# A change to a kernel

A Trainium2 kernel in Tile for eight cores. Each change is traced through the code before it is run; then its result is given, and at the end why.

## The inputs

From the reference program:

~~~python
kernel_name = 'mk_adj_preln_d4_adj_r2_d4028e'
~~~

The reference program's inputs, by name, type and shape, before any split over the cores:

~~~text
x: bfloat16 [3327, 256]
adj: bfloat16 [3327, 3327]
L0_gnn_W: bfloat16 [256, 256]
L0_gnn_a: bfloat16 [512, 1]
L0_gnn_wtrans: bfloat16 [512, 256]
L1_gnn_W: bfloat16 [256, 256]
L1_gnn_b: bfloat16 [256]
L2_gnn_weight: bfloat16 [256, 256]
L3_gnn_t: bfloat16 [1]
L3_gnn_weight: bfloat16 [256, 256]
~~~

## The kernel

This version passes the check below.

~~~python
from contextlib import ExitStack
from concourse import bass, mybir
from concourse.masks import make_identity
ALU = mybir.AluOpType
ACT = mybir.ActivationFunctionType
AX = mybir.AxisListType
BF = mybir.dt.bfloat16
F32 = mybir.dt.float32
I32 = mybir.dt.int32
N = 3327
D = 256
OWN = 416
NT = 4
SZ = [112, 112, 96, 96]
OFF = [0, 112, 224, 320]
KN = [7, 7, 6, 6]
K0 = [0, 7, 14, 20]
NK = 26
TAIL = 16
SH = 2
RING = 6
PW = 416 + SH
EPS = 1e-5
GROUPS = [list(range(8))]
def input_shard_spec():
    return {}
def kernel(tc, ins, outs):
    nc = tc.nc
    x, adj, out = ins["x"], ins["adj"], outs[0]
    with (
        tc.sbuf_pool(name="sb", bufs=1) as sb,
        tc.sbuf_pool(name="wk", bufs=2) as wk,
        tc.psum_pool(name="ps", bufs=1) as ps,
    ):
        def acc_tile(t, shape, dt, nm):
            return ps.tile(shape, dt, name=nm, tag=f"acc{t}")
        def z_tile(shape, dt, nm):
            return ps.tile(shape, dt, name=nm, tag="z", bufs=2)
        def m_tile(shape, dt, nm):
            return ps.tile(shape, dt, name=nm, tag="m", bufs=2)
        def load_rows(eng, pid, dst, src, f, t):
            body = bass.AP(src, 0, [[NK * f, 128], [f, NK - 1], [1, f]])
            kn = KN[t] - (t == 3)
            rows = body[bass.ds(pid * 16, 16), K0[t]:K0[t] + kn, :].rearrange("p a f -> a p f")
            eng.dma_start(out=dst[0:16 * kn, t, 0:f], in_=rows)
            if t == 3:
                tail = bass.AP(src, (NK - 1) * f, [[NK * f, 127], [1, f]])
                last = (pid * OWN + (OWN - 1)) % N
                eng.dma_start(out=dst[80:95, t, 0:f], in_=tail[bass.ds(pid * 16, 15), :])
                eng.dma_start(out=dst[95:96, t, 0:f], in_=src[bass.ds(last, 1), :])
        front = ExitStack()
        front.enter_context(tc.manual_schedule())
        W0 = sb.tile([128, 2, D], BF, name="W0")
        abc = sb.tile([128, 2, D], BF, name="abc")
        xin = sb.tile([128, NT, D], BF, name="xin")
        A = sb.tile([128, NT, 3328], BF, name="A")
        idf = sb.tile([128, 128], F32, name="idf")
        idb = sb.tile([128, 128], BF, name="idb")
        epst = sb.tile([128, 1], F32, name="epst")
        m1t = sb.tile([128, 1], F32, name="m1t")
        onesW = sb.tile([128, 34], BF, name="onesW")
        onesA, onesR = onesW[:, 2:34], onesW[:, 0:32]
        U2B = sb.tile([128, NK, 32], BF, name="U2B")
        sel = sb.tile([128, 3], F32, name="sel")
        mv = sb.tile([128, NT, 2], F32, name="mv")
        wh1 = sb.tile([128, NT], F32, name="wh1")
        T = sb.tile([128, NK, OWN], BF, name="T")
        PM = sb.tile([128, 2 * NK + RING, PW], BF, name="PM")
        MP, MM = PM[:, 0:NK], PM[:, NK:2 * NK]
        PX = sb.tile([128, NK + RING, OWN], BF, name="PX")
        rxA = sb.tile([128, NK, D + 2], BF, name="rxA")
        rxB = sb.tile([128, NK, D], BF, name="rxB")
        hM = sb.tile([128, NK, D], BF, name="hM")
        warm = hM[:, 0:2, :].rearrange("p k f -> p (k f)")
        nc.vector.memset(warm, 0.0)
        nc.gpsimd.memset(A[:, 0, N:N + 1], 0.0)
        nc.scalar.dma_start(out=W0[:], in_=ins["L0_gnn_W"][:, :].rearrange("(b p) f -> p b f", p=128))
        nc.scalar.dma_start(out=abc[:], in_=ins["L0_gnn_a"][:, :].rearrange("(w f) o -> (o w) f", w=2).partition_broadcast(128))
        pid_s = nc.sync.partition_id()
        pid_a = nc.scalar.partition_id()
        pid_g = nc.gpsimd.partition_id()
        load_rows(nc.sync, pid_s, xin, x, D, 0)
        load_rows(nc.sync, pid_s, A, adj, N, 0)
        load_rows(nc.gpsimd, pid_g, xin, x, D, 1)
        load_rows(nc.scalar, pid_a, xin, x, D, 2)
        load_rows(nc.gpsimd, pid_g, xin, x, D, 3)
        nc.gpsimd.memset(A[:, 1:NT, N:N + 1], 0.0)
        for t in range(1, NT):
            load_rows(nc.sync, pid_s, A, adj, N, t)
        nc.scalar.preload_act_table_set("natural_log_exp_and_others")
        def keep_warm(n, src, w):
            for _ in range(n):
                nc.tensor.matmul(w[:], lhsT=src[:, 0:128], rhs=src, start=True, stop=True)
        keep_warm(11, warm[:, 0:416], z_tile([128, 416], F32, "warmup"))
        make_identity(nc, idf[:])
        nc.vector.memset(epst[:], EPS)
        nc.vector.memset(m1t[:], -1.0)
        nc.vector.memset(onesW[:], 0.0)
        nc.vector.memset(onesW[:, 2:3], 1.0)
        nc.vector.memset(mv[:], 1.0)
        nc.gpsimd.memset(wh1[:], 0.0)
        nc.gpsimd.memset(U2B[:], 0.0)
        nc.gpsimd.memset(MP[:, :, 0:1], 1.0)
        nc.gpsimd.memset(MP[:, :, 1:2], 0.0)
        nc.gpsimd.affine_select(out=MP[:, NK - 1, 0:1], in_=MP[:, NK - 1, 0:1], compare_op=ALU.is_ge, fill=0.0, base=126, pattern=[[0, 1]], channel_multiplier=-1)
        class Exchange:
            def __init__(self, dst, w):
                self.dst, self.w = dst, w
                self.es = ExitStack()
                self.cc = self.es.enter_context(tc.collective(replica_groups=GROUPS, shared_outs=[dst[:]], sems=NT))
                self.inc = [0] * NT
            def view(self, t):
                return self.dst[:, K0[t]:K0[t] + KN[t], 0:self.w]
            def send(self, t, src):
                self.inc[t] = self.cc.remote_dma_broadcast_einops(
                    self.view(t), src[:SZ[t], 0:self.w], remote_sem=self.cc.sems[t],
                    repeat="R (a p) f -> S (R p) a f", sizes={"p": 16})
            def wait(self, t):
                self.cc.wait_inc(self.cc.sems[t], self.inc[t], acquire=[self.view(t)])
            def close(self):
                self.es.close()
        def cols(t):
            return slice(SH + OFF[t], SH + OFF[t] + SZ[t])
        trs = {}
        def transposes(t, tj, tag):
            s = SZ[t]
            At = A[:s, t, :].rearrange("i (P k) -> i k P", k=NK)
            alloc = {"z": z_tile, "m": m_tile}.get(tag) or (lambda *a: acc_tile(tag, *a))
            pt = alloc([128, KN[tj], s], BF, f"tr{t}_{tj}")
            for a in range(KN[tj]):
                nc.tensor.matmul(pt[:, a, :], lhsT=At[:, K0[tj] + a, :], rhs=idb[:s, :s], is_transpose=True, start=True, stop=True)
            trs[t, tj] = pt
        def evac(t, tj, act=False):
            dst = T[:, K0[tj]:K0[tj] + KN[tj], OFF[t]:OFF[t] + SZ[t]]
            if act:
                nc.scalar.copy(dst, trs[t, tj][:])
            else:
                nc.vector.tensor_copy(dst, trs[t, tj][:])
        def mask(t, tj, eng=None):
            ks = slice(K0[tj], K0[tj] + KN[tj])
            (eng or nc.vector).tensor_scalar(out=MP[:, ks, cols(t)], in0=T[:, ks, OFF[t]:OFF[t] + SZ[t]], scalar1=0.0, scalar2=None, op0=ALU.is_gt)
        def strip_sum(pd, c, first, final, ones, src):
            nc.tensor.matmul(pd[32 * c:32 * c + 32, :], lhsT=ones, rhs=src, start=first, stop=final, tile_position=(0, 32 * c), skip_group_check=True)
        def stat(t):
            st = wk.tile([128, 6], F32, name="st")
            nc.vector.bn_stats(out=st[:SZ[t]], in_=xin[:SZ[t], t, :])
            nc.vector.bn_aggr(out=mv[:SZ[t], t, :], in_=st[:SZ[t]])
        lnv = sb.tile([128, NT], F32, name="lnv")
        rstd = sb.tile([128, NT], F32, name="rstd")
        nmr = sb.tile([128, NT], F32, name="nmr")
        mine0 = sb.tile([128, NT, D + 2], BF, name="mine0")
        own2 = sb.tile([128, NT], F32, name="own2")
        wab = sb.tile([128, 2, D], F32, name="wab")
        def inv_std(p):
            nc.scalar.activation(out=lnv[:, p], in_=mv[:, p, 1], func=ACT.Ln, bias=epst[:])
            nc.scalar.activation(out=rstd[:, p], in_=lnv[:, p], func=ACT.Exp, scale=-0.5)
        def shift(p):
            nc.vector.scalar_tensor_tensor(out=nmr[:, p], in0=mv[:, p, 0], scalar=-1.0, in1=rstd[:, p], op0=ALU.mult, op1=ALU.mult)
        def h0(t):
            s = SZ[t]
            nc.scalar.activation(out=mine0[:s, t, 0:D], in_=xin[:s, t, :], func=ACT.Relu, scale=rstd[:s, t:t + 1], bias=nmr[:s, t:t + 1])
        def dot(t, w, out):
            s = SZ[t]
            junk = wk.tile([128, D], F32, name="junk")
            nc.vector.tensor_tensor_reduce(out=junk[:s], in0=mine0[:s, t, 0:D], in1=wab[:s, w, :], scale=1.0, scalar=0.0, op0=ALU.mult, op1=ALU.add, accum_out=out[:s, t:t + 1])
        def split(p, s):
            hi, lo = mine0[:s, p, D], mine0[:s, p, D + 1]
            nc.vector.tensor_copy(hi, own2[:s, p])
            nc.vector.tensor_tensor(out=lo, in0=own2[:s, p], in1=hi, op=ALU.subtract)
        LO, HI = slice(0, 2), slice(2, 4)
        ex = Exchange(rxA, D + 2)
        wac = sb.tile([128, 2, 2], F32, name="wac")
        for b in range(2):
            for w in range(2):
                junk = wk.tile([128, D], F32, name="junk")
                nc.vector.tensor_tensor_reduce(out=junk[:], in0=W0[:, b, :], in1=abc[:, w, :], scale=1.0, scalar=0.0, op0=ALU.mult, op1=ALU.add, accum_out=wac[:, b, w:w + 1])
        nc.vector.tensor_copy(idb[:], idf[:])
        pws = {}
        for w in (1, 0):
            pws[w] = m_tile([128, D], F32, "pw")
            for b in range(2):
                nc.tensor.matmul(pws[w][:, b * 128:(b + 1) * 128], lhsT=wac[:, b, w:w + 1].to_broadcast([128, 128]), rhs=idf[:], start=True, stop=True)
        wacb = sb.tile([128, 2, 2], BF, name="wacb")
        nc.vector.tensor_copy(wacb[:], wac[:])
        def norms():
            for w in range(2):
                for b in range(2):
                    wcol = wacb[:, b, w:w + 1]
                    nc.tensor.matmul(pn[:, w:w + 1], lhsT=wcol.to_broadcast([128, 128]), rhs=wcol, start=(w == 0 and b == 0), stop=(b == 1), skip_group_check=True)
        pn = z_tile([128, 2], F32, "pn")
        nrm = sb.tile([128, 2], F32, name="nrm")
        lim = sb.tile([128, 1], F32, name="lim")
        fast = sb.tile([128, 1], F32, name="fast")
        sc = sb.tile([128, 1], F32, name="sc")
        fl = sb.tile([1, 1], I32, name="fl")
        xr = sb.tile([128, NT, D], F32, name="xr")
        Wt = sb.tile([128, 4, D], BF, name="Wt")
        w1bc = sb.tile([128, OWN], F32, name="w1bc")
        rho = sb.tile([128, OWN], BF, name="rho")
        def own_scores(t):
            s = SZ[t]
            nc.tensor.matmul(pb[:, OFF[t]:OFF[t] + s], lhsT=wh1[:s, t:t + 1].to_broadcast([s, 128]), rhs=idf[:s, :s], start=True, stop=True)
        norms()
        for tj in range(4):
            transposes(0, tj, tj)
        stat(0), stat(1)
        inv_std(LO)
        shift(LO)
        stat(2)
        nc.scalar.copy(wab[:, 1, :], pws[1][:])
        h0(0)
        stat(3)
        h0(1)
        inv_std(HI)
        nc.scalar.copy(wab[:, 0, :], pws[0][:])
        dot(0, 1, own2)
        shift(HI)
        h0(2), h0(3)
        dot(1, 1, own2)
        split(LO, 112)
        ex.send(0, mine0[:, 0])
        ex.send(1, mine0[:, 1])
        evac(0, 0, True)
        transposes(1, 0, "z")
        transposes(1, 1, "z")
        dot(0, 0, wh1)
        dot(1, 0, wh1)
        pb = m_tile([128, OWN], F32, "pb")
        own_scores(0)
        own_scores(1)
        nc.vector.tensor_copy(nrm[:], pn[:])
        nc.vector.scalar_tensor_tensor(out=lim[:], in0=nrm[:, 0:1], scalar=0.64, in1=nrm[:, 1:2], op0=ALU.mult, op1=ALU.add)
        nc.vector.tensor_scalar(out=fast[:], in0=lim[:], scalar1=9.4, scalar2=None, op0=ALU.is_le)
        dot(2, 0, wh1)
        nc.vector.tensor_scalar(out=fl[:], in0=fast[0:1], scalar1=0.5, scalar2=None, op0=ALU.is_lt)
        nc.vector.tensor_scalar(out=sc[:], in0=fast[:], scalar1=-0.2, scalar2=None, op0=ALU.mult)
        dot(3, 0, wh1)
        own_scores(2)
        own_scores(3)
        dot(2, 1, own2)
        dot(3, 1, own2)
        split(HI, 96)
        mask(0, 0, nc.gpsimd)
        ex.send(2, mine0[:, 2])
        ex.send(3, mine0[:, 3])
        nc.gpsimd.memset(Wt[:, 0, 0:2], 0.0)
        evac(0, 1, True)
        transposes(2, 0, 0)
        transposes(2, 1, 1)
        evac(1, 1, True)
        nc.scalar.activation(out=rho[:], in_=pb[:], func=ACT.Exp, scale=0.8)
        nc.scalar.copy(w1bc[:], pb[:])
        evac(0, 2, True)
        evac(0, 3, True)
        evac(1, 0)
        mask(1, 0)
        evac(2, 0)
        mask(2, 0)
        transposes(3, 0, "m")
        evac(2, 1, True)
        evac(3, 0)
        mask(3, 0)
        for t in range(NT):
            ex.wait(t)
        ex.close()
        flag = nc.values_load(fl[0:1, 0:1], min_val=0, max_val=1)
        with tc.If(flag > 0):
            Ef = rxB[:].rearrange("p k f -> p (k f)").bitcast(F32)
            Xf = hM[:].rearrange("p k f -> p (k f)").bitcast(F32)
            X = Xf.rearrange("p (P k) -> p P k", k=NK)
            E3 = Ef.rearrange("p (k P) -> p k P", k=NK)
            wh2s = sb.tile([128, NK], F32, name="wh2s")
            ext = sb.tile([128, 2, NT], F32, name="ext")
            top = sb.tile([128, 2, NT], F32, name="top")
            nc.vector.tensor_tensor(out=wh2s[:], in0=rxA[:, :, D], in1=rxA[:, :, D + 1], op=ALU.add)
            nc.vector.tensor_tensor(out=E3, in0=idf[:].unsqueeze(1).to_broadcast([128, NK, 128]), in1=wh2s[:].unsqueeze(2).to_broadcast([128, NK, 128]), op=ALU.mult)
            for k in range(0, NK, 4):
                n = min(4, NK - k)
                pz = acc_tile(k // 4 % 2, [128, 4, 128], F32, "pz")
                nc.tensor.matmul(pz[:, 0:n, :].rearrange("p k P -> p (k P)"), lhsT=m1t[:].to_broadcast([128, 128]), rhs=Ef[:, 128 * k:128 * (k + n)], start=True, stop=True)
                nc.scalar.activation(out=X[:, :, k:k + n].rearrange("p P k -> p k P"), in_=pz[:, 0:n, :], func=ACT.Copy, scale=-1.0)
            nc.vector.memset(ext[:], 0.0)
            for t in range(NT):
                s = SZ[t]
                for w in range(2):
                    nc.vector.tensor_scalar(out=Ef[:s], in0=A[:s, t, :], scalar1=0.0, scalar2=1.0, op0=ALU.is_gt, op1=ALU.subtract)
                    nc.vector.scalar_tensor_tensor(out=Ef[:s], in0=Ef[:s], scalar=1e30, in1=Xf[:s], op0=ALU.mult, op1=(ALU.add, ALU.subtract)[w])
                    nc.vector.tensor_reduce(out=ext[:s, w, t:t + 1], in_=Ef[:s], axis=AX.X, op=ALU.max)
            for w in range(2):
                nc.vector.tensor_tensor(out=ext[:, w], in0=wh1[:], in1=ext[:, w], op=(ALU.add, ALU.subtract)[w])
                nc.vector.scalar_tensor_tensor(out=top[:, w], in0=ext[:, w], scalar=0.2, in1=ext[:, w], op0=ALU.mult, op1=ALU.max)
            pts = []
            for w in range(2):
                pt = acc_tile(2 + w, [128, OWN], F32, "pt")
                for t in range(NT):
                    s = SZ[t]
                    nc.tensor.matmul(pt[:, OFF[t]:OFF[t] + s], lhsT=top[:s, w, t:t + 1].to_broadcast([s, 128]), rhs=idf[:s, :s], start=True, stop=True)
                pts.append(pt)
            for k in range(0, NK, 8):
                n = min(8, NK - k)
                full = [128, n, OWN]
                Eg = Ef[:, 0:n * OWN].rearrange("p (k i) -> p k i", i=OWN)
                Xg = Xf[:, 0:n * OWN].rearrange("p (k i) -> p k i", i=OWN)
                nc.vector.tensor_tensor(out=Eg, in0=w1bc[:].unsqueeze(1).to_broadcast(full), in1=wh2s[:, k:k + n].unsqueeze(2).to_broadcast(full), op=ALU.add)
                nc.vector.scalar_tensor_tensor(out=Eg, in0=Eg, scalar=0.2, in1=Eg, op0=ALU.mult, op1=ALU.max)
                for w, dst in ((0, PX[:, k:k + n, :]), (1, MM[:, k:k + n, SH:])):
                    nc.vector.tensor_tensor(out=Xg, in0=Eg, in1=pts[w][:].unsqueeze(1).to_broadcast(full), op=ALU.subtract)
                    nc.vector.tensor_scalar(out=Xg, in0=Xg, scalar1=(1.0, -1.0)[w], scalar2=0.0, op0=ALU.mult, op1=ALU.min)
                    nc.scalar.activation(out=dst, in_=Xg, func=ACT.Exp)
        nc.sync.dma_start(out=Wt[:], in_=ins["L0_gnn_wtrans"][:, :].rearrange("(b p) f -> p b f", p=128))
        W1 = sb.tile([128, 2, D], BF, name="W1")
        nc.sync.dma_start(out=W1[:], in_=ins["L1_gnn_W"][:, :].rearrange("(b p) f -> p b f", p=128))
        W2r = sb.tile([128, 2, D], BF, name="W2r")
        nc.sync.dma_start(out=W2r[:], in_=ins["L2_gnn_weight"][:, :].rearrange("(b p) f -> p b f", p=128))
        W3 = sb.tile([128, 2, D], BF, name="W3")
        nc.sync.dma_start(out=W3[:], in_=ins["L3_gnn_weight"][:, :].rearrange("(b p) f -> p b f", p=128))
        b1 = sb.tile([128, D], BF, name="b1")
        nc.sync.dma_start(out=b1[:], in_=ins["L1_gnn_b"][:].unsqueeze(0).partition_broadcast(128))
        tsb = sb.tile([128, 1], BF, name="tsb")
        nc.sync.dma_start(out=tsb[:], in_=ins["L3_gnn_t"][:].unsqueeze(0).partition_broadcast(128))
        def spread(pd):
            ds = [wk.tile([128, 224], F32, name=f"ds{h}", bufs=1) for h in range(2)]
            nc.vector.tensor_copy(ds[0][:], pd[:, 0:224])
            nc.scalar.copy(ds[1][:, 0:192], pd[:, 224:OWN])
            return ds
        def to_columns(ds):
            pr = m_tile([128, NT, 3], F32, "pr")
            for t in range(NT):
                o = OFF[t] % 224
                nc.tensor.matmul(pr[:SZ[t], t, :], lhsT=ds[t // 2][:, o:o + SZ[t]], rhs=sel[:], start=True, stop=True)
            return pr
        def collect(pr, res):
            nc.vector.tensor_copy(res[:112, 0:2, :], pr[:112, 0:2, :])
            nc.vector.tensor_copy(res[:96, 2:4, :], pr[:96, 2:4, :])
        dsum = sb.tile([128, NT, 3], F32, name="dsum")
        dis = sb.tile([128, NT], F32, name="dis")
        lnd = sb.tile([128, NT], F32, name="lnd")
        neg = sb.tile([128, NT], F32, name="neg")
        rec = sb.tile([128, NT, 2], F32, name="rec")
        emp = sb.tile([128, NT], F32, name="emp")
        sg2 = sb.tile([128, 2, D], BF, name="sg2")
        W2 = sb.tile([128, 2, D], BF, name="W2")
        Wd = sb.tile([128, 2, D], BF, name="Wd")
        ts = sb.tile([128, 1], F32, name="ts")
        omt = sb.tile([128, 1], F32, name="omt")
        cb = sb.tile([128, D], BF, name="cb")
        nc.gpsimd.memset(dsum[:], 1.0)
        accs = [acc_tile(t, [128, 4, SZ[t] + (SH if t == 0 else 0)], F32, f"y{t}") for t in range(NT)]
        Y0 = [SH, 0, 0, 0]
        def att(k, t):
            s = SZ[t]
            for sg, P, h in ((0, MP, rxA), (1, MM, hM)):
                lo = 0 if (t == 0 and sg == 0) else Y0[t]
                for b in range(2):
                    nc.tensor.matmul(accs[t][:, 2 * sg + b, lo:Y0[t] + s], lhsT=h[:, k, b * 128:(b + 1) * 128], rhs=P[:, k, SH + OFF[t] - Y0[t] + lo:SH + OFF[t] + s], start=(k == 0 and b == 0 and sg == 0), stop=(k == NK - 1), skip_group_check=True)
        wh2 = sb.tile([128, NK], F32, name="wh2")
        nw2 = sb.tile([128, NK], F32, name="nw2")
        v1 = sb.tile([128, NK], F32, name="v1")
        v2 = sb.tile([128, NK], F32, name="v2")
        u2 = sb.tile([128, NK], F32, name="u2")
        def factors(ks):
            nc.vector.tensor_tensor(out=wh2[:, ks], in0=rxA[:, ks, D], in1=rxA[:, ks, D + 1], op=ALU.add)
            nc.vector.tensor_scalar(out=nw2[:, ks], in0=wh2[:, ks], scalar1=-0.8, scalar2=None, op0=ALU.mult)
            nc.scalar.activation(out=v1[:, ks], in_=wh2[:, ks], func=ACT.Exp)
            nc.scalar.activation(out=v2[:, ks], in_=wh2[:, ks], func=ACT.Exp, scale=0.2)
            if ks.start == 0:
                scores(0)
                positive(0), positive(1)
            nc.scalar.activation(out=u2[:, ks], in_=wh2[:, ks], func=ACT.Exp, scale=sc[:])
            nc.gpsimd.tensor_copy(U2B[:, ks, 1], u2[:, ks])
        def scores(k0):
            for k in (k0, k0 + 1):
                nc.scalar.activation(out=PM[:, 2 * NK + k % RING, SH:], in_=w1bc[:], func=ACT.Exp, scale=-0.8, bias=nw2[:, k:k + 1])
        def scaled(k0):
            for k in (k0, k0 + 1):
                if k % 3 == 2 and k > 6:
                    nc.scalar.activation(out=hM[:, k, :], in_=rxA[:, k, 0:D], func=ACT.Copy, scale=u2[:, k:k + 1])
                else:
                    nc.gpsimd.tensor_scalar(out=hM[:, k, :], in0=rxA[:, k, 0:D], scalar1=u2[:, k:k + 1], scalar2=None, op0=ALU.mult)
        def positive(k):
            nc.vector.tensor_scalar(out=PX[:, NK + k % RING, :], in0=rho[:], scalar1=v1[:, k:k + 1], scalar2=v2[:, k:k + 1], op0=ALU.mult, op1=ALU.max)
        def row_sums(k0):
            for d in range(2):
                strip_sum(pdd, d, False, k0 == NK - 2, onesA, MP[:, k0 + d, SH:])
            for d in range(2):
                strip_sum(pdd, 2 + d, False, k0 == NK - 2, U2B[:, k0 + d, :], MM[:, k0 + d, SH:])
        def degrees(ks):
            for k in ks:
                strip_sum(pdd, k % 4, False, False, onesR, T[:, k, :])
        transposes(3, 1, "z")
        transposes(1, 2, "z")
        transposes(2, 2, "m")
        pdd = m_tile([128, OWN], F32, "pdd")
        keep_warm(4, T[:, 0, :], pdd)
        for k in range(7):
            strip_sum(pdd, k % 4, k < 4, False, onesR, T[:, k, :])
        factors(slice(0, 7))
        late = {2: ((0, 1), (1, 1)), 4: ((2, 1), (3, 1)), 8: ((2, 2),), 10: ((3, 2),), 14: ((2, 3), (3, 3))}
        pool = {0: (0, 2), 4: (1, 2), 8: (0, 3), 12: (1, 3)}
        back = {0: ((3, 1),), 2: ((1, 2), (2, 2)), 6: ((3, 2),), 8: ((1, 3),), 10: ((2, 3),), 12: ((3, 3),)}
        forth = {2: ((3, 2),), 4: ((1, 3),), 6: ((2, 3),), 8: ((3, 3),)}
        for k0 in range(0, NK, 2):
            kk, slot = slice(k0, k0 + 2), k0 % RING
            nc.vector.tensor_tensor(out=MM[:, kk, SH:], in0=PM[:, bass.ds(flag * (k0 - NK - slot) + (2 * NK + slot), 2), SH:], in1=MP[:, kk, SH:], op=ALU.min)
            if k0 == 0:
                scaled(0)
            if k0 + 2 < NK:
                scores(k0 + 2)
                scaled(k0 + 2)
                if k0 > 0:
                    positive(k0 + 2), positive(k0 + 3)
            nc.vector.tensor_tensor(out=MP[:, kk, SH:], in0=PX[:, bass.ds(flag * (k0 - NK - slot) + (NK + slot), 2), :], in1=MP[:, kk, SH:], op=ALU.mult)
            if k0 == 0:
                positive(2), positive(3)
                factors(slice(7, NK))
            for t, tj in late.get(k0, ()):
                mask(t, tj)
            if k0 in pool:
                mask(*pool[k0], nc.gpsimd)
            for p in back.get(k0, ()):
                evac(*p, True)
            for k in (k0, k0 + 1):
                for t in range(NT if k0 < NK - TAIL else 2):
                    att(k, t)
            for p in forth.get(k0, ()):
                transposes(*p, "z")
            row_sums(k0)
            if k0 in (8, 10, 12, 14):
                degrees(range(7 + (k0 - 8) * 19 // 8, 7 + (k0 - 6) * 19 // 8))
            if k0 == 16:
                nc.scalar.mul(Wt[:, 2:4, :], Wt[:, 2:4, :], -1.0)
                nc.vector.tensor_tensor(out=Wd[:], in0=Wt[:, 0:2, :], in1=Wt[:, 2:4, :], op=ALU.add)
                nc.vector.tensor_reduce(out=sel[:], in_=idf[:].rearrange("p (c m) -> p m c", m=32)[:, 0:3, :], axis=AX.X, op=ALU.add)
            if k0 == 18:
                nc.scalar.activation(out=sg2[:], in_=W2r[:], func=ACT.Sign)
            if k0 == 20:
                pw2 = z_tile([128, 2, D], BF, "pw2")
                for ob in range(2):
                    for db in range(2):
                        nc.tensor.matmul(pw2[:, db, ob * 128:(ob + 1) * 128], lhsT=sg2[:, ob, db * 128:(db + 1) * 128], rhs=idb[:], is_transpose=True, start=True, stop=True)
            if k0 == 22:
                nc.scalar.copy(W2[:], pw2[:])
        for t in range(NT):
            nc.gpsimd.tensor_scalar(out=xr[:SZ[t], t, :], in0=xin[:SZ[t], t, :], scalar1=1.0, scalar2=None, op0=ALU.subtract)
        nc.gpsimd.tensor_copy(ts[:], tsb[:])
        nc.gpsimd.tensor_scalar(out=omt[:], in0=ts[:], scalar1=-1.0, scalar2=1.0, op0=ALU.mult, op1=ALU.add)
        def stats(t):
            s = SZ[t]
            st = wk.tile([128, 6], F32, name="st")
            nc.vector.bn_stats(out=st[:s], in_=xr[:s, t, :])
            nc.vector.bn_aggr(out=mv[:s, t, :], in_=st[:s])
        def inv_norm(t, bias):
            s = SZ[t]
            lv = wk.tile([128, 2], F32, name="lv", bufs=4)
            nc.scalar.activation(out=lv[:s, 0:1], in_=mv[:s, t, 1:2], func=ACT.Ln, bias=epst[:s])
            kw = {} if bias is None else {"bias": bias}
            nc.scalar.activation(out=lv[:s, 1:2], in_=lv[:s, 0:1], func=ACT.Exp, scale=-0.5, **kw)
            return lv[:s, 1:2]
        def centre(t, eng):
            s = SZ[t]
            q = wk.tile([128, D], F32, name="q")
            eng.tensor_scalar(out=q[:s], in0=xr[:s, t, :], scalar1=mv[:s, t, 0:1], scalar2=0.0, op0=ALU.subtract, op1=ALU.max)
            return q
        def scale_to(t, q, r, dst):
            nc.vector.tensor_scalar(out=dst, in0=q[:SZ[t]], scalar1=r, scalar2=None, op0=ALU.mult)
        def outgoing(nm):
            return wk.tile([128, D], BF, name=nm, tag="mine", bufs=8)
        class Layer:
            def __init__(self, nm, rx, apart=False):
                self.ac = []
                for t in range(NT):
                    a = acc_tile(t, [128, 2, 112], F32, f"{nm}{t}")
                    b = m_tile([128, 112], F32, f"{nm}{t}b") if apart and t == 3 else a[:, 1]
                    self.ac.append((a[:, 0], b, a))
                self.rx, self.seen, self.yt = rx, set(), {}
            def passes(self, tj, *tiles, halves=((0, 1),), part=slice(None)):
                for ti in tiles:
                    s = SZ[ti]
                    for bs in halves:
                        for k in range(K0[tj], K0[tj] + KN[tj])[part]:
                            for b in bs:
                                bank = ti, b if self.ac[ti][1].tensor is not self.ac[ti][0].tensor else 0
                                nc.tensor.matmul(self.ac[ti][b][:, :s], lhsT=self.rx[:, k, b * 128:(b + 1) * 128], rhs=T[:, k, OFF[ti]:OFF[ti] + s], start=(bank not in self.seen), stop=(k == NK - 1), skip_group_check=True)
                                self.seen.add(bank)
            def take(self, t, by=None):
                s = SZ[t]
                if by is None or t < 3:
                    yt = wk.tile([128, 4, 112], BF, name="yt")
                    nc.scalar.activation(out=yt[:, 0:2, :s], in_=self.ac[t][2][:, :, :s], func=ACT.Copy, scale=1.0 if by is None else by)
                    self.yt[t] = yt[:, 0], yt[:, 1]
                else:
                    ya = wk.tile([128, 112], BF, name="ya")
                    yb = wk.tile([128, 112], BF, name="yb")
                    nc.scalar.activation(out=ya[:, :s], in_=self.ac[t][0][:, :s], func=ACT.Copy, scale=by)
                    nc.vector.tensor_scalar(out=yb[:, :s], in0=self.ac[t][1][:, :s], scalar1=by, scalar2=None, op0=ALU.mult)
                    self.yt[t] = ya, yb
            def project(self, t, W, z=None):
                s = SZ[t]
                first = z is None
                z = z_tile([128, D], F32, "z") if first else z
                for b in range(2):
                    nc.tensor.matmul(z[:s, :], lhsT=self.yt[t][b][:, :s], rhs=W[:, b, :], start=(first and b == 0), stop=(b == 1), skip_group_check=True)
                return z
        zs, yts, us, ezs, lvs, dgs, sts, qs = {}, {}, {}, {}, {}, {}, {}, {}
        def tail0(t, ks):
            for k in ks:
                att(k, t)
        def take0(t):
            s, y0 = SZ[t], Y0[t]
            yt = wk.tile([128, 4, 112], BF, name="yt")
            if t == 0:
                nc.scalar.copy(yt[:, 2:4, :s], accs[t][:, 2:4, y0:y0 + s])
                nc.vector.tensor_copy(yt[:, 0:2, :s], accs[t][:, 0:2, y0:y0 + s])
            else:
                nc.scalar.copy(yt[:, :, :s], accs[t][:, :, y0:y0 + s])
            yts[t] = yt
        def project0(t):
            s, yt = SZ[t], yts[t]
            z = z_tile([128, 2, D], F32, "z0")
            for sg in (1, 0):
                for b in range(2):
                    nc.tensor.matmul(z[:s, sg, :], lhsT=yt[:, 2 * sg + b, :s], rhs=Wt[:, 2 * sg + b, :], start=(b == 0 and sg == 1), stop=(b == 1 and sg == 1), skip_group_check=True)
            zs[t] = z
        def add_mean(t):
            s = SZ[t]
            nc.tensor.matmul(zs[t][:s, 0, :], lhsT=dgs[t][:s, :s], rhs=cb[:s, :], start=False, stop=True, skip_group_check=True)
        def shift0(t):
            s = SZ[t]
            u = wk.tile([128, D], F32, name="u", tag="u")
            nc.scalar.activation(out=u[:s], in_=zs[t][:s, 0, :], func=ACT.Identity, scale=rec[:s, t, 0:1], bias=1.0)
            us[t] = u
        def weigh0(t):
            s = SZ[t]
            nc.vector.scalar_tensor_tensor(out=us[t][:s], in0=zs[t][:s, 1, :], scalar=rec[:s, t, 1:2], in1=us[t][:s], op0=ALU.mult, op1=ALU.add)
        def exp0(t):
            s = SZ[t]
            ez = wk.tile([128, D], F32, name="ez")
            nc.scalar.activation(out=ez[:s], in_=us[t][:s], func=ACT.Exp, bias=m1t[:s])
            ezs[t] = ez
        def elu0(t):
            s, u = SZ[t], us[t]
            nc.vector.scalar_tensor_tensor(out=u[:s], in0=ezs[t][:s], scalar=1.0, in1=u[:s], op0=ALU.min, op1=ALU.max)
        def add0(t):
            s, u = SZ[t], us[t]
            nc.vector.tensor_tensor(out=xr[:s, t, :], in0=u[:s], in1=xr[:s, t, :], op=ALU.add)
        def bn0(t):
            sts[t] = wk.tile([128, 6], F32, name="st")
            nc.vector.bn_stats(out=sts[t][:SZ[t]], in_=xr[:SZ[t], t, :])
        def aggr0(t):
            s = SZ[t]
            nc.vector.bn_aggr(out=mv[:s, t, :], in_=sts[t][:s])
            lvs[t] = inv_norm(t, lnd[:s, t:t + 1])
        def centre0(t):
            qs[t] = centre(t, nc.vector)
        def final0(t):
            m = outgoing("mine1")
            scale_to(t, qs[t], lvs[t], m[:SZ[t], :])
            ex.send(t, m)
        ex = Exchange(rxB, D)
        ds = spread(pdd)
        hm = wk.tile([128, 2], BF, name="hm")
        nc.vector.tensor_scalar(out=hm[:], in0=accs[0][:, 0:2, 0], scalar1=1.0 / N, scalar2=None, op0=ALU.mult)
        take0(0)
        tail = [range(k, k + 4) for k in range(NK - TAIL, NK, 4)]
        tail0(2, tail[0][:2])
        prd = to_columns(ds)
        project0(0)
        collect(prd, dsum)
        nc.vector.tensor_scalar(out=emp[:], in0=dsum[:, :, 0], scalar1=0.0, scalar2=None, op0=ALU.is_equal)
        nc.vector.scalar_tensor_tensor(out=rec[:], in0=dsum[:, :, 0:2], scalar=0.0, in1=dsum[:, :, 0:2], op0=ALU.is_equal, op1=ALU.add)
        for t in range(NT):
            s = SZ[t]
            dgs[t] = wk.tile([128, 112], BF, name="dg", bufs=4)
            (nc.gpsimd if t else nc.vector).tensor_scalar(out=dgs[t][:s, :s], in0=idb[:s, :s], scalar1=emp[:s, t:t + 1], scalar2=None, op0=ALU.mult)
        nc.vector.reciprocal(rec[:], rec[:])
        pc = m_tile([128, D], F32, "pc")
        for b in range(2):
            nc.tensor.matmul(pc[:], lhsT=hm[:, b:b + 1].to_broadcast([128, 128]), rhs=Wd[:, b, :], start=(b == 0), stop=(b == 1))
        nc.scalar.copy(cb[:], pc[:])
        take0(1)
        tail0(2, tail[0][2:])
        add_mean(0)
        tail0(2, tail[1])
        project0(1)
        shift0(0)
        nc.vector.tensor_scalar(out=lnd[:], in0=dsum[:, :, 2], scalar1=1e-30, scalar2=None, op0=ALU.max)
        nc.vector.tensor_scalar(out=neg[:], in0=dsum[:, :, 2], scalar1=0.0, scalar2=-1e30, op0=ALU.is_le, op1=ALU.mult)
        weigh0(0)
        add_mean(1)
        tail0(2, tail[2])
        tail0(2, tail[3])
        exp0(0)
        shift0(1)
        nc.scalar.activation(out=lnd[:], in_=lnd[:], func=ACT.Ln)
        elu0(0)
        weigh0(1)
        add0(0)
        exp0(1)
        bn0(0)
        nc.vector.scalar_tensor_tensor(out=lnd[:], in0=lnd[:], scalar=-0.5, in1=neg[:], op0=ALU.mult, op1=ALU.add)
        take0(2)
        tail0(3, tail[0])
        aggr0(0)
        elu0(1)
        centre0(0)
        add0(1)
        final0(0)
        project0(2)
        add_mean(2)
        for ks in tail[1:]:
            tail0(3, ks)
        bn0(1)
        shift0(2)
        aggr0(1)
        centre0(1)
        weigh0(2)
        final0(1)
        exp0(2)
        elu0(2)
        take0(3)
        add0(2)
        bn0(2)
        ex.wait(0)
        a1 = Layer("a1", rxB)
        a1.passes(0, 0, part=slice(0, 4))
        project0(3)
        add_mean(3)
        a1.passes(0, 0, part=slice(4, 7))
        shift0(3)
        aggr0(2)
        centre0(2)
        weigh0(3)
        exp0(3)
        final0(2)
        elu0(3)
        add0(3)
        bn0(3)
        aggr0(3)
        centre0(3)
        final0(3)
        nc.scalar.activation(out=dis[:], in_=lnd[:], func=ACT.Exp)
        for t in range(1, NT):
            ex.wait(t)
        ex.close()
        ex1 = Exchange(rxA, D)
        def finish1(t):
            s = SZ[t]
            z = a1.project(t, W1)
            zz = wk.tile([128, D], F32, name="zz", tag="u")
            nc.vector.scalar_tensor_tensor(out=zz[:s], in0=z[:s], scalar=dis[:s, t:t + 1], in1=b1[:s], op0=ALU.mult, op1=ALU.add)
            total = wk.tile([128, 1], F32, name="total")
            nc.vector.scalar_tensor_tensor(out=xr[:s, t, :], in0=zz[:s], scalar=0.0, in1=xr[:s, t, :], op0=ALU.max, op1=ALU.add, accum_out=total[:s])
            m = outgoing("mine2")
            nc.vector.tensor_scalar(out=m[:s, :], in0=xr[:s, t, :], scalar1=float(D), scalar2=total[:s], op0=ALU.mult, op1=ALU.is_gt)
            ex1.send(t, m)
        a1.passes(0, 1, 2, 3)
        a1.passes(1, 0, 1)
        a1.passes(2, 0, 1)
        a1.passes(1, 2)
        a1.passes(3, 0)
        a1.take(0)
        a1.passes(3, 1)
        finish1(0)
        a1.take(1)
        a1.passes(2, 2)
        finish1(1)
        a1.passes(1, 3)
        a1.passes(3, 2)
        a1.take(2)
        a1.passes(2, 3)
        finish1(2)
        a1.passes(3, 3)
        a1.take(3)
        ex1.wait(0)
        a2 = Layer("a2", rxA)
        a2.passes(0, 0)
        finish1(3)
        for t in range(1, NT):
            ex1.wait(t)
        ex1.close()
        ex2 = Exchange(rxB, D)
        mine3 = {}
        def finish2(t):
            s = SZ[t]
            z = a2.project(t, W2)
            nc.vector.scalar_tensor_tensor(out=xr[:s, t, :], in0=z[:s], scalar=0.0, in1=xr[:s, t, :], op0=ALU.max, op1=ALU.add)
            stats(t)
        def send2(t):
            m = mine3[t] = outgoing("mine3")
            r = inv_norm(t, None)
            scale_to(t, centre(t, nc.vector), r, m[:SZ[t], :])
            ex2.send(t, m)
        a2.passes(0, 1)
        a2.passes(1, 0, 1)
        a2.passes(2, 0, 1)
        a2.passes(0, 2)
        a2.passes(3, 0)
        a2.take(0)
        a2.passes(3, 1)
        finish2(0)
        a2.take(1)
        send2(0)
        a2.passes(1, 2)
        finish2(1)
        a2.passes(2, 2)
        a2.passes(3, 2)
        a2.take(2)
        send2(1)
        a2.passes(0, 3)
        finish2(2)
        a2.passes(1, 3)
        a2.passes(2, 3)
        a2.passes(3, 3)
        a2.take(3)
        send2(2)
        ex2.wait(0)
        a3 = Layer("a3", rxB, True)
        a3.passes(0, 0)
        finish2(3)
        send2(3)
        for t in range(1, NT):
            ex2.wait(t)
        ex2.close()
        ex3 = Exchange(rxA, D)
        hT = {}
        def own_part(t):
            s = SZ[t]
            ph = m_tile([128, 2, 112], BF, "ph")
            for b in range(2):
                nc.tensor.matmul(ph[:, b, :s], lhsT=mine3[t][:s, b * 128:(b + 1) * 128], rhs=idb[:s, :s], is_transpose=True, start=True, stop=True)
            hT[t] = sb.tile([128, 2, 112], BF, name=f"hT{t}")
            nc.scalar.activation(out=hT[t][:, :, :s], in_=ph[:, :, :s], func=ACT.Copy, scale=omt[:])
        def finish3(t):
            s = SZ[t]
            z = a3.project(t, W3, zh[t])
            m = outgoing("mine4")
            nc.vector.tensor_tensor(out=m[:s, :], in0=z[:s], in1=xr[:s, t, :], op=ALU.add)
            ex3.send(t, m)
        zh = {}
        def own_rows(t):
            s = SZ[t]
            zh[t] = z_tile([128, D], F32, "z")
            for b in range(2):
                nc.tensor.matmul(zh[t][:s, :], lhsT=hT[t][:, b, :s], rhs=W3[:, b, :], start=(b == 0), stop=False, skip_group_check=True)
        def take3(t):
            a3.take(t, ts[:])
        a3.passes(1, 0)
        a3.passes(0, 1)
        a3.passes(1, 1)
        own_part(0)
        own_part(1)
        a3.passes(2, 0)
        own_rows(0)
        own_rows(1)
        a3.passes(2, 1)
        own_part(2)
        a3.passes(3, 0)
        take3(0)
        own_part(3)
        a3.passes(3, 1)
        finish3(0)
        take3(1)
        a3.passes(0, 2)
        finish3(1)
        a3.passes(1, 2)
        own_rows(2)
        a3.passes(2, 2)
        a3.passes(3, 2)
        take3(2)
        a3.passes(0, 3)
        finish3(2)
        own_rows(3)
        for b in range(2):
            for tj in range(1, 4):
                a3.passes(tj, 3, halves=((b,),))
        take3(3)
        finish3(3)
        for t in range(NT):
            ex3.wait(t)
        ex3.close()
        body = bass.AP(out, 0, [[NK * D, 128], [D, NK - 1], [1, D]])
        for t in range(NT):
            kn = KN[t] - (t == 3)
            (nc.gpsimd if t == 2 else nc.sync).dma_start(out=body[:, K0[t]:K0[t] + kn, :], in_=rxA[:, K0[t]:K0[t] + kn, 0:D])
        tail = bass.AP(out, (NK - 1) * D, [[NK * D, 127], [1, D]])
        nc.sync.dma_start(out=tail, in_=rxA[:127, NK - 1, 0:D])
        front.close()
~~~

## The check

Each version is built for the chip and then run in the instruction-level simulator with its race detector on. The run must end, and the outputs must be finite and agree with the reference within bounds. A version can fail by a data race, a semaphore race, a deadlock, NaN or inf, wrong values, a read of memory that it has not written, or a refusal by the build. The simulator fills memory that was never written with NaN and refuses most reads of bytes that still belong to an earlier tile. Tile gives a tile its slot at its first write; tiles of one tag take their slots in the order in which the code first writes them, while other ready work may be reordered; a deadlock over slots is found when the kernel is built. The race detector takes semaphore waits and drains, with what follows from them, as order. Queue order serves between TensorE's matmuls and transposes, except in the row-tile case below; on another engine it does not order a compute instruction's write after an earlier compute instruction's read, whatever the distance. It also counts as data races, when nothing orders them, two engines on one PSUM bank and 32-partition quadrant, reads included; two matmuls from different row tiles of one tiling mode into one bank and quadrant; and two Pool instructions in which different Q7 cores both read or both write the same 16 partitions, the cores being counted from each operand's start partition. A wait on an engine's compute instruction covers its earlier compute instructions. Most reads of SBUF or PSUM bytes last written under another tensor's name are refused, padding included.

## Change 1, to the kernel above

~~~diff
--- before.py
+++ after.py
@@ -222,6 +222,7 @@
         ex.send(1, mine0[:, 1])
         evac(0, 0, True)
         transposes(1, 0, "z")
+        evac(1, 0, True)
         transposes(1, 1, "z")
         dot(0, 0, wh1)
         dot(1, 0, wh1)
@@ -246,18 +247,15 @@
         nc.gpsimd.memset(Wt[:, 0, 0:2], 0.0)
         evac(0, 1, True)
         transposes(2, 0, 0)
-        transposes(2, 1, 1)
-        evac(1, 1, True)
         nc.scalar.activation(out=rho[:], in_=pb[:], func=ACT.Exp, scale=0.8)
         nc.scalar.copy(w1bc[:], pb[:])
         evac(0, 2, True)
         evac(0, 3, True)
-        evac(1, 0)
         mask(1, 0)
         evac(2, 0)
         mask(2, 0)
         transposes(3, 0, "m")
-        evac(2, 1, True)
+        transposes(2, 1, "z")
         evac(3, 0)
         mask(3, 0)
         for t in range(NT):
@@ -363,10 +361,8 @@
             nc.vector.tensor_scalar(out=nw2[:, ks], in0=wh2[:, ks], scalar1=-0.8, scalar2=None, op0=ALU.mult)
             nc.scalar.activation(out=v1[:, ks], in_=wh2[:, ks], func=ACT.Exp)
             nc.scalar.activation(out=v2[:, ks], in_=wh2[:, ks], func=ACT.Exp, scale=0.2)
-            if ks.start == 0:
-                scores(0)
-                positive(0), positive(1)
             nc.scalar.activation(out=u2[:, ks], in_=wh2[:, ks], func=ACT.Exp, scale=sc[:])
+        def sum_weights(ks):
             nc.gpsimd.tensor_copy(U2B[:, ks, 1], u2[:, ks])
         def scores(k0):
             for k in (k0, k0 + 1):
@@ -387,32 +383,44 @@
         def degrees(ks):
             for k in ks:
                 strip_sum(pdd, k % 4, False, False, onesR, T[:, k, :])
-        transposes(3, 1, "z")
-        transposes(1, 2, "z")
-        transposes(2, 2, "m")
         pdd = m_tile([128, OWN], F32, "pdd")
         keep_warm(4, T[:, 0, :], pdd)
+        transposes(3, 1, "m")
         for k in range(7):
             strip_sum(pdd, k % 4, k < 4, False, onesR, T[:, k, :])
+        late = {2: ((0, 1), (1, 1)), 4: ((2, 1), (3, 1)), 8: ((2, 2),), 10: ((3, 2),), 14: ((2, 3),), 16: ((3, 3),)}
+        pool = {0: (0, 2), 6: (1, 2), 8: (0, 3), 12: (1, 3)}
+        back = {0: ((1, 1), (2, 1)), 2: ((3, 1),), 4: ((1, 2),), 6: ((2, 2),), 8: ((3, 2),), 10: ((1, 3),), 12: ((2, 3),), 14: ((3, 3),)}
+        forth = {0: ((1, 2),), 2: ((2, 2),), 4: ((3, 2),), 6: ((1, 3),), 8: ((2, 3),), 10: ((3, 3),)}
+        def negative(k, n):
+            slot = k % RING
+            nc.vector.tensor_tensor(out=MM[:, k:k + n, SH:], in0=PM[:, bass.ds(flag * (k - NK - slot) + (2 * NK + slot), n), SH:], in1=MP[:, k:k + n, SH:], op=ALU.min)
+        def masked(k, n):
+            slot = k % RING
+            nc.vector.tensor_tensor(out=MP[:, k:k + n, SH:], in0=PX[:, bass.ds(flag * (k - NK - slot) + (NK + slot), n), :], in1=MP[:, k:k + n, SH:], op=ALU.mult)
         factors(slice(0, 7))
-        late = {2: ((0, 1), (1, 1)), 4: ((2, 1), (3, 1)), 8: ((2, 2),), 10: ((3, 2),), 14: ((2, 3), (3, 3))}
-        pool = {0: (0, 2), 4: (1, 2), 8: (0, 3), 12: (1, 3)}
-        back = {0: ((3, 1),), 2: ((1, 2), (2, 2)), 6: ((3, 2),), 8: ((1, 3),), 10: ((2, 3),), 12: ((3, 3),)}
-        forth = {2: ((3, 2),), 4: ((1, 3),), 6: ((2, 3),), 8: ((3, 3),)}
+        scores(0)
+        positive(0), positive(1)
+        scaled(0)
+        sum_weights(slice(0, 7))
         for k0 in range(0, NK, 2):
-            kk, slot = slice(k0, k0 + 2), k0 % RING
-            nc.vector.tensor_tensor(out=MM[:, kk, SH:], in0=PM[:, bass.ds(flag * (k0 - NK - slot) + (2 * NK + slot), 2), SH:], in1=MP[:, kk, SH:], op=ALU.min)
             if k0 == 0:
-                scaled(0)
+                for k in (0, 1):
+                    negative(k, 1)
+                    masked(k, 1)
+            else:
+                negative(k0, 2)
+            if k0 == 2:
+                masked(k0, 2)
             if k0 + 2 < NK:
                 scores(k0 + 2)
                 scaled(k0 + 2)
-                if k0 > 0:
-                    positive(k0 + 2), positive(k0 + 3)
-            nc.vector.tensor_tensor(out=MP[:, kk, SH:], in0=PX[:, bass.ds(flag * (k0 - NK - slot) + (NK + slot), 2), :], in1=MP[:, kk, SH:], op=ALU.mult)
-            if k0 == 0:
-                positive(2), positive(3)
+                positive(k0 + 2), positive(k0 + 3)
+            if k0 > 2:
+                masked(k0, 2)
+            if k0 == 2:
                 factors(slice(7, NK))
+                sum_weights(slice(7, NK))
             for t, tj in late.get(k0, ()):
                 mask(t, tj)
             if k0 in pool:
~~~

### Trace

1. Hunks in order.
 - Hunk 1: adds `evac(1, 0, True)` on Scalar between `transposes(1, 0, "z")` and `transposes(1, 1, "z")`; touches T and a z slot.
 - Hunk 2: drops `transposes(2, 1, 1)`, `evac(1, 1, True)`, the Vector `evac(1, 0)` and `evac(2, 1, True)`; adds `transposes(2, 1, "z")` after `transposes(3, 0, "m")`.
 - Hunk 3: `factors` loses scores/positive and the U2B copy, which becomes `sum_weights`.
 - Hunk 4: tr1_2 and tr2_2 move into the loop; tr3_1 moves to tag m after pdd; `late`, `pool`, `back`, `forth` are rewritten; `negative` and `masked` are new, with one-block calls at k0=0; positive(2),(3) and the second `factors` move.

2. z slots (two). First writes in order: warmup, pn, tr1_0, tr1_1, tr2_1, then from `forth`: tr1_2 (0), tr2_2 (2), tr3_2 (4), tr1_3 (6), tr2_3 (8), tr3_3 (10), then pw2 (20). Does any one need a slot whose reader comes behind it on a waiting engine?
 - tr1_1 can take pn's slot, freed by the Vector copy into `nrm`. That copy follows dot(0,0) and dot(1,0), which need `wab[:, 0, :]` from a Scalar copy ahead of `evac(0, 0, True)`. The new Scalar evac(1,0) needs only tr1_0, ahead of tr1_1 on TensorE. No cycle.
 - tr2_1 needs tr1_0, freed by that new evac.
 - tr1_2 needs tr1_1, evacuated by `back` 0, ahead of `forth` 0 in the same trip. tr2_2 needs tr2_1 (`back` 0), tr3_2 needs tr1_2 (`back` 4), tr1_3 needs tr2_2 (6), tr2_3 needs tr3_2 (8), tr3_3 needs tr1_3 (10).
 - pw2 at 20 needs tr2_3, evacuated at 12.
 All fit.

3. m slots (two): pw1, pw0, pb, tr3_0, pdd, tr3_1, pr. pdd takes pb's slot after rho and w1bc have read it; tr3_1 takes tr3_0's after `evac(3, 0)`. pr takes tr3_1's slot after `back` 2. A transpose tile is at most 7 x 112 x 2 = 1568 bytes, inside one 2 KiB bank. This chain closes as well.

4. acc tags: acc0 goes from tr0_0 to tr2_0 to y0; acc1 now goes from tr0_1 straight to y1, with `evac(0, 1, True)` between. Nothing is left waiting.

5. Early T reads. `keep_warm(4, T[:, 0, :], pdd)` and the seven strips read T blocks 0..6 over all 416 columns. Are the four tj=0 evacuations ahead? evac(0,0), the new evac(1,0), evac(2,0) and evac(3,0) all are, so columns 0..415 exist. mask(1,0) also stands after evac(1,0).

6. `factors` and the ring. The first trip has w2 factors for k 0..6. Before the loop scores(0), positive(0),(1), scaled(0) use k 0 and 1. Trip 0 does negative(0,1), masked(0,1), negative(1,1), masked(1,1), then fills k 2,3. Trip 2 does negative(2,2), masked(2,2), then fills k 4,5, all below 7, then calls factors for 7..25. Trip 4 fills 6 and 7, after that call. U2B for k 0..6 is set before row_sums(0) and the rest at trip 2, before row_sums(8).
 Index with flag 0: 2*26 + k%6, at most 56+1 within 58. With flag 1: k+26, which is MM; for PX it is k. In each block negative reads MP before masked overwrites it. All right.

7. Masks against evacuations and first need.
 - tj=1 (blocks 7..13, needed at trip 6): (0,1),(1,1) at 2 after `back` 0; (2,1),(3,1) at 4 after `back` 0 and 2.
 - tj=2 (14..19, needed at 14): (0,2) at 0; (1,2) at 6 after `back` 4; (2,2) at 8 after 6; (3,2) at 10 after 8.
 - tj=3 (20..25, needed at 20): (0,3) at 8; (1,3) at 12 after 10; (2,3) at 14 after 12; (3,3) at 16 after 14.
 Every mask reads written T.

8. The other reader of T is `degrees`, whose trip condition `if k0 in (8, 10, 12, 14)` is outside the diff, so the evacuations moved under it. Does each range see all four row tiles? The ranges from `range(7 + (k0 - 8) * 19 // 8, 7 + (k0 - 6) * 19 // 8)`:
 - k0=8: 7 to 7 + 38//8 = 11, so k 7..10. tj=1 is complete after `back` 2.
 - k0=10: 11 to 7 + 76//8 = 16, so k 11..15. Blocks 14,15 are tj=2; (3,2) came at `back` 8. Fine.
 - k0=12: 16 to 7 + 114//8 = 21, so k 16..20. Block 20 is K0[3], that is tj=3.
 - k0=14: 21 to 26.

9. Follow k=20 at trip 12. It reads `T[:, k, :]`, columns 0..415. Block 20 is written by evac(0,3) (columns 0..111, early), evac(1,3) (112..223, `back` 10), evac(2,3) (224..319, `back` 12, ahead of degrees in that trip) and evac(3,3) (320..415). The old `back` had `12: ((3, 3),)`; the new one has `14: ((3, 3),)`. So at trip 12 `strip_sum(pdd, 0, False, False, onesR, T[:, 20, :])` reads columns 320..415 that no instruction has written.
 Could something else have written them? T is a bufs=1 tile of its own; its only writer is `evac`, and the only one for these columns is evac(3,3), later in program order. The dependency tracker can only hold that write behind this read, since the read is first in the code. `front` enters `tc.manual_schedule()`; even if Scalar ran ahead, the write would be ordered after the read.

10. Consequence. The bytes hold the NaN fill. The lhsT `onesR` has a one only in column 2, but zero times NaN is NaN, so, were the read let through, pdd columns 320..415 in partitions 0..31 would turn NaN. The first event is the read of unwritten memory itself; NaN in the sums could only follow from it.

11. Remaining places. Trip 14 degrees 21..25 comes after `back` 14, so it is whole. evac on Scalar from PSUM to SBUF bf16 is legal, and one-block `bass.ds` slices keep matching shapes [128, 1, 416].

12. Weighing: slots, ring, masks and factors all hold. One fault is certain on every schedule: at trip 12 the degree strip for block 20 precedes evac(3,3). The forecast is a read of never-written SBUF; should the simulator only report its product, it would appear as NaN.

Verdict before the run: it reads memory that it has not written, or goes out of bounds (chance of passing: 3 in 100).

### Result

The version read memory that it had not written, or went out of bounds.

~~~text
concourse.bass_interp.WorkerFailure: Worker process crashed during simulation: 1 (exit code 1), 2 (exit code 1), 3 (exit code 1), 4 (exit code 1), 5 (exit code 1), 6 (exit code 1), 7 (exit code 1), 8 (exit code 1)
Worker 1 raised RuntimeError: Attempt to read data for sbuf tensor T_118 (id: 19) accessed memory that's partially uninitialized
(The other workers' errors are in this exception's `raised`, and on stderr.)
~~~

## Trying a fix

Step 9 found it: `T_118` in the message is `T`, whose block 20, columns 320..415, is read by trip 12's degrees before `back` 14. A repair can supply `evac(3, 3)` by trip 12; tr3_3 exists since `forth` 10, so `back` 12 can take it.

~~~diff
--- before.py
+++ after.py
@@ -391,5 +391,5 @@
         late = {2: ((0, 1), (1, 1)), 4: ((2, 1), (3, 1)), 8: ((2, 2),), 10: ((3, 2),), 14: ((2, 3),), 16: ((3, 3),)}
         pool = {0: (0, 2), 6: (1, 2), 8: (0, 3), 12: (1, 3)}
-        back = {0: ((1, 1), (2, 1)), 2: ((3, 1),), 4: ((1, 2),), 6: ((2, 2),), 8: ((3, 2),), 10: ((1, 3),), 12: ((2, 3),), 14: ((3, 3),)}
+        back = {0: ((1, 1), (2, 1)), 2: ((3, 1),), 4: ((1, 2),), 6: ((2, 2),), 8: ((3, 2),), 10: ((1, 3),), 12: ((2, 3), (3, 3))}
         forth = {0: ((1, 2),), 2: ((2, 2),), 4: ((3, 2),), 6: ((1, 3),), 8: ((2, 3),), 10: ((3, 3),)}
         def negative(k, n):
~~~

Within a trip the `back` loop precedes `degrees`, so all four row tiles of blocks 20..25 are written before trips 12 and 14 read them. tr3_3 takes the z slot of tr1_3, freed at `back` 10 ahead of `forth` 10, so no slot cycle arises. The mask (3,3) at 16 still follows. No space is added. The remaining risk is a second fault, hidden by this early stop, in the reordered factors or the one-block calls. Chance of passing: 88 in 100.

The patched version passed the check.

The run confirms that moving `evac(3, 3)` into `back` 12 cures the fault and that the reordered factors and one-block calls pass with it; the patched version was not run on a chip. Only block 20 is read as early as trip 12; blocks 21 to 25 come along, since one `evac` writes all six. It gives up part of the change's pacing: trip 12 again evacuates a tile that the change had put in trip 14. Block 20's strip alone could instead join trip 14's range.

## Why change 1 failed

The rule that decides the case comes from the code's order and the check: most reads of bytes whose first write comes only later in the code are refused, this strip's matmul among them. Before the change, `12: ((3, 3),)` protected the strip, because the `back` loop stands ahead of `degrees` within a trip. A chip would be harmed (not run): the strip would sum whatever SBUF held there into the degrees of 96 rows.

The trace in hindsight. The forecast was right. Steps 8 and 9 decided it by working out the unchanged `degrees` ranges and setting block 20 against the new `back` table.

Step 4 is false: it says "acc1 now goes from tr0_1 straight to y1". The fallback's `pz = acc_tile(k // 4 % 2, ...)` lies between, making seven tiles, three of them on acc1 and four on acc0. The same holds for its "acc0 goes from tr0_0 to tr2_0 to y0". They sit in the `tc.If` arm, and the patched version keeps them and passes, so no fault follows.

Two steps are incomplete without harm. Step 6 names `row_sums(8)`, though `row_sums(6)` already reads block 7 of U2B; trip 2 comes before both. Step 8 calls `degrees` the other reader of T, but `Layer.passes` reads T too, only after the loop, when every evacuation stands ahead of it.

The message settles that the read of T itself is refused, which step 12 had left open against a report of NaN. The patched version's pass shows that the check finds no second fault behind it.

To carry over. When a change moves writes to a later loop trip, recompute the index ranges of every reader of that buffer, including readers outside the diff, and compare the last block of each trip with the writer's trip.
